# A change to a kernel

A Trainium2 kernel in raw Bass. Each change is traced through the code before it is run; then its result is given, and at the end why.

## The inputs

From the reference program:

~~~python
kernel_name = 'mk_xattn_ffn_d1_seqx_r4_3cb367'
~~~

The reference program's inputs, by name, type and shape:

~~~text
x: float32 [4, 1024, 256]
ctx_768: float32 [4, 77, 192]
mask_BxS2_bf1: bool [4, 77]
L0_xattn_Wq: float32 [256, 256]
L0_xattn_Wk: float32 [192, 256]
L0_xattn_Wv: float32 [192, 256]
L0_xattn_Wo: float32 [256, 256]
L0_ffn_shared_up: float32 [1024, 256]
L0_ffn_shared_gate: float32 [1024, 256]
L0_ffn_shared_down: float32 [256, 1024]
L0_ffn_routed_up: float32 [7, 1024, 256]
L0_ffn_routed_gate: float32 [7, 1024, 256]
L0_ffn_routed_down: float32 [7, 256, 1024]
L0_ffn_router_w: float32 [7, 256]
~~~

## The kernel

This version passes the check below. Parts that the changes do not touch are left out, as marked.

~~~python
import concourse.bass as bass
from concourse import mybir
from contextlib import ExitStack
F32 = mybir.dt.float32
F32R = mybir.dt.float32r
I32 = mybir.dt.int32
U8 = mybir.dt.uint8
BF16 = mybir.dt.bfloat16
ACT = mybir.ActivationFunctionType
ALU = mybir.AluOpType
AX = mybir.AxisListType
P = 128
B, N, D = 4, 1024, 256
M, DC = 77, 192
H, HD = 16, 16
F, E = 1024, 7
TOK = B * N
TILES = TOK // P
TPB_LOG = 3
KT = D // P
HH = H // 2
SC = HH * M
CH = -(-SC // P)
SP_ = CH * P
VW = HD + 1
FIRST_HEAD = [c * P // M for c in range(CH)]
HEADS_IN = [min(HH - 1, (c * P + P - 1) // M) - c * P // M + 1 for c in range(CH)]
HMAX = max(HEADS_IN)
BLK = 256
NBLK = TOK // BLK
FT = F // P
WCOLS = 3 * KT * F
EPS_LN = 1e-5
EPS_TOP = 1e-9
UNROLL = 4
LX = 3
PIECE = WCOLS // TILES
WCH = 1024
NW = WCOLS // WCH
GU_CHUNKS = 2 * KT * F // WCH
VCOLS = CH * HMAX * VW
ARENA = (UNROLL + 4 + KT) * D - KT * (D - P) + 2 * KT * SP_
CONST_COLS = [P, KT * D, KT * D, KT * E, HH, CH * HMAX, P, 2 * E]
CONST_LOADS, CTX_LOADS = 2, 3
ROUTE_AT = 3
def cut(o, n):
    return slice(o, o + n)
def bc(ap, axis, n):
    a = ap.unsqueeze(axis)
    return a.to_broadcast([n if k == axis else s for k, s in enumerate(a.shape)])
def program(nc, x, ctx_w, mask, mask_t, experts, consts, token_no, pads, out):
    xn2_d = nc.dram_tensor("xn2_d", (TOK + P, D), F32, kind="Internal").ap()
    x1_d = nc.dram_tensor("x1_d", (TOK, D), F32, kind="Internal").ap()
    val_d = nc.dram_tensor("val_d", (B * KT, SP_, VW), F32, kind="Internal").ap()
    table_d = nc.dram_tensor("table_d", (E * TOK, 2), I32, kind="Internal").ap()
    with ExitStack() as stack:
        def sb(name, shape, dt=F32):
            return stack.enter_context(nc.sbuf_tensor(name, shape, dt))
        def sem(name):
            return stack.enter_context(nc.semaphore(name))
        def sems(name, n):
            return [sem(f"{name}{k}") for k in range(n)]
# ... lines 63 to 70 left out
        def part(phase, *shape):
            n = 1
            for k in shape:
                n *= k
            o = taken[phase]
            taken[phase] = o + n
            assert taken[phase] <= ARENA
            ap = arena[:, cut(o, n)]
            if len(shape) == 2:
                ap = ap.rearrange("p (a b) -> p a b", a=shape[0])
            return ap
# ... lines 82 to 87 left out
        xin = part("B", 2, D)
        x1b = part("B", 2, D)
# ... lines 90 to 103 left out
        logits = sb("logits", [P, TILES, E])
# ... lines 105 to 116 left out
        def route_part(k):
            return routes[:, cut(k * TILES * E, TILES * E)].rearrange("p (t e) -> p t e", e=E)
        def route_col(k):
            return routes[:, cut(6 * TILES * E + k * TILES, TILES)]
# ... lines 121 to 138 left out
        ps = stack.enter_context(nc.psum_tensor("ps", [P, 8, 512], F32))
        S0, T0, T1, M1, M2 = 0, 4, 5, 6, 7
        XT_BANK, GATE, UP, Y_BANK, RANK = 0, 1, 3, 5, 7
# ... lines 142 to 151 left out
        ld_const, ld_ctx, ld_raw0, ld_pads = sem("ld_const"), sem("ld_ctx"), sem("ld_raw0"), sem("ld_pads")
        dv_zero, st_zero, dv_link, pe_keys, pe_vals, dv_keys = (sem(n) for n in ("dv_zero", "st_zero", "dv_link", "pe_keys", "pe_vals", "dv_keys"))
        dv_valx, st_val, ld_valc, dv_vals, dv_parts, po_lay = (sem(n) for n in ("dv_valx", "st_val", "ld_valc", "dv_vals", "dv_parts", "po_lay"))
        ld_xa, ld_xr = sems("ld_xa", UNROLL), sems("ld_xr", 2)
        st_x1, st_xn2 = sems("st_x1", 2), sems("st_xn2", 2)
        dv_bn1, dv_ag1, dv_bn2, dv_ag2 = (sem(n) for n in ("dv_bn1", "dv_ag1", "dv_bn2", "dv_ag2"))
        po_eps1, po_pow1, po_dev1, po_eps2, po_pow2, po_dev2 = (sem(n) for n in ("po_eps1", "po_pow1", "po_dev1", "po_eps2", "po_pow2", "po_dev2"))
        ac_xn, ac_xn2, po_whi, po_wlo = (sem(n) for n in ("ac_xn", "ac_xn2", "po_whi", "po_wlo"))
        pe_xt, pe_qp, pe_ot, pe_wo, pe_x2t, pe_r = (sem(n) for n in ("pe_xt", "pe_qp", "pe_ot", "pe_wo", "pe_x2t", "pe_r"))
        pe_s, pe_pta, pe_ptb, pe_pv = (sems(n, 2) for n in ("pe_s", "pe_pta", "pe_ptb", "pe_pv"))
        ac_xnt, ac_qt, ac_ont, ac_x2t = (sem(n) for n in ("ac_xnt", "ac_qt", "ac_ont", "ac_x2t"))
        ac_exp, ac_pt = sems("ac_exp", 2), sems("ac_pt", 2)
        dv_max, dv_sub, dv_pt, dv_ql = sems("dv_max", 2), sems("dv_sub", 2), sems("dv_pt", 2), sem("dv_ql")
        dv_rc, dv_norm, dv_x1, dv_l = (sem(n) for n in ("dv_rc", "dv_norm", "dv_x1", "dv_l"))
        dv_shifted, ac_route, dv_masks, pe_rank, dv_pos, dv_counts, st_table = (sem(n) for n in ("dv_shifted", "ac_route", "dv_masks", "pe_rank", "dv_pos", "dv_counts", "st_table"))
        b_xin, b_x1, b_out, b_gather, b_slots_g, b_held, b_add = (sem(n) for n in ("b_xin", "b_x1", "b_out", "b_gather", "b_slots_g", "b_held", "b_add"))
        b_t, b_xhi, b_xlo, b_y, b_ysb = (sem(n) for n in ("b_t", "b_xhi", "b_xlo", "b_y", "b_ysb"))
        b_g, b_u, b_silu, b_h, b_hhi, b_hlo = (sems(n, 4) for n in ("b_g", "b_u", "b_silu", "b_h", "b_hhi", "b_hlo"))
        ld_raw, b_whi, b_wlo = sem("ld_raw"), sem("b_whi"), sem("b_wlo")
        waited = {name: sem(f"{name}_waited") for name in ("DVE", "Pool", "SP")}
        block = stack.enter_context(nc.Block())
        def lay(eng, b, what, halves=range(KT)):
            for h in halves:
                if what == "values":
                    i = eng.tensor_tensor(vals[:, b, h, :].rearrange("p (c j w) -> p c j w", c=CH, j=HMAX),
                                          bc(val_c[:, b, h, :].rearrange("p (c w) -> p c w", c=CH), 2, HMAX),
                                          bc(valsel_s, 3, VW), ALU.mult)
                else:
                    for k_m, keys in ((km_hi, keys_hi), (km_lo, keys_lo)):
                        i = eng.tensor_tensor(keys[:, b, h, :].rearrange("p (h k) -> p h k", h=HH),
                                              bc(k_m[:, h, cut(b * M, M)].bitcast(F32), 1, HH), bc(head_s, 2, M), ALU.mult)
            return i
        def phase_a(eng, step, first, last, with_batch=False):
            batch = lambda f: [f] if with_batch else []
            lo, hi = UNROLL, TILES - UNROLL
            for i in range(first, lo):
                step(i % UNROLL, lambda o, i=i: 0 <= i + o < TILES, lambda o, i=i: i + o, *batch(lambda o, i=i: (i + o) >> TPB_LOG))
            with eng.Fori(lo // UNROLL, hi // UNROLL) as u:
                t = u * UNROLL
                at = {o: eng.snap(t + o, min_val=lo + o, max_val=hi - UNROLL + o)
                      for o in range(-LX - 1, 2 * UNROLL)}
                if with_batch:
                    of_body = eng.snap(u >> 1, min_val=0, max_val=B - 1)
                    before = eng.snap((t - 1) >> TPB_LOG, min_val=0, max_val=B - 1)
                    batches = {-1: before, **{o: of_body for o in range(UNROLL)}}
                for j in range(UNROLL):
                    step(j, lambda o: True, lambda o, j=j: at[j + o], *batch(lambda o, j=j: batches[j + o]))
            for i in range(hi, last + 1):
                step(i % UNROLL, lambda o, i=i: 0 <= i + o < TILES, lambda o, i=i: i + o, *batch(lambda o, i=i: (i + o) >> TPB_LOG))
        def uses(tile, slot, ring):
            return ((tile - slot) >> (ring.bit_length() - 1)) + 1
        def routed(eng, begin, new_expert, finish):
            g = eng.alloc_register(f"{eng.engine.name}_g")
            def next_block(e, b, was, now, v=None):
                n = eng.snap(g, min_val=NBLK + 1, max_val=(E + 1) * NBLK - 1)
                begin(e, b, n, was, now, v)
                eng.reg_add(g, g, 1)
            def blocks(e, par):
                n = eng.value_load(counts[0:1, 0, bass.ds(e, 1)], min_val=1, max_val=NBLK)
                with eng.Fori(0, 3) as q:
                    with eng.If(q * 5 + 1 < n):
                        with eng.Fori(0, 5) as j:
                            b = eng.snap(q * 5 + j + 1, min_val=1, max_val=NBLK - 1)
                            with eng.If(b < n):
                                next_block(e, b, par, par)
                            eng.nop()
                    eng.nop()
            eng.wait_ge(dv_counts, 1)
            begin(0, 0, NBLK, 0, 1, None)
            eng.reg_mov(g, NBLK + 1)
            if new_expert:
                new_expert(0, 1, None)
            blocks(0, 1)
            with eng.Fori(0, (E - 1) // 2) as v:
                v = eng.snap(v, min_val=0, max_val=(E - 1) // 2 - 1)
                for k in range(2):
                    e = eng.snap(v * 2 + (1 + k), min_val=1 + k, max_val=E - 2 + k)
                    next_block(e, 0, 1 - k, k, v)
                    if new_expert:
                        new_expert(e, k, v)
                    blocks(e, k)
            finish(eng.snap(g, min_val=NBLK + E, max_val=(E + 1) * NBLK))
        def apart(eng):
            eng.sem_inc(waited[eng.engine.name], 1)
        def rows(ap, r, n=2):
            return ap[bass.ds(r, n * P), :].rearrange("(t p) d -> p t d", p=P)
        @block.sync
        def _(sp):
            sp.dma_start(consts_s[:], consts).then_inc(ld_const, 16)
            sp.dma_start(token_s[:], token_no).then_inc(ld_const, 16)
            for i in range(UNROLL):
                sp.dma_start(xa[:, i, :], x[cut(i * P, P), :]).then_inc(ld_xa[i], 16)
            sp.dma_start(table_d, pads).then_inc(ld_pads, 16)
            sp.wait_ge(dv_zero, 1)
            sp.dma_start(xn2_d[cut(TOK, P), :], zero[:]).then_inc(st_zero, 16)
            sp.dma_start(out[cut(TOK, P), :], zero[:]).then_inc(st_zero, 16)
            sp.dma_start(val_d[:, SC:, :].rearrange("b r w -> r b w"),
                         zero[0:SP_ - SC, 0:B * KT * VW].rearrange("r (b w) -> r b w", w=VW)).then_inc(st_val, 16)
# ... lines 250 to 256 left out
                         val_d.rearrange("g (c p) w -> p (g c) w", p=P)).then_inc(ld_valc, 16)
            sp.wait_ge(dv_vals, 1)
            sp.dma_start(raw[:], experts[0]).then_inc(ld_raw0, 16)
            def step(s, has, tile):
                if has(-2):
                    sp.wait_ge(dv_x1, tile(-2) + 1)
                if has(0):
                    sp.dma_start(xr[:, s % 2, :], x[bass.ds(tile(0) * P, P), :]).then_inc(ld_xr[s % 2], 16)
                if has(-2):
                    sp.dma_start(x1_d[bass.ds(tile(-2) * P, P), :], x1[:, s % 2, :]).then_inc(st_x1[s % 2], 16)
                    sp.wait_ge(ac_xn2, tile(-2) + 1)
                    sp.dma_start(xn2_d[bass.ds(tile(-2) * P, P), :], xn2[:, s % 2, :]).then_inc(st_xn2[s % 2], 16)
                if has(0) and has(UNROLL):
                    sp.wait_ge(ac_xn, tile(0) + 1)
                    sp.dma_start(xa[:, s, :], x[bass.ds(tile(UNROLL) * P, P), :]).then_inc(ld_xa[s], 16)
            phase_a(sp, step, 0, TILES + 1)
            for k in range(2):
                sp.wait_ge(st_x1[k], 16 * (TILES // 2))
                sp.wait_ge(st_xn2[k], 16 * (TILES // 2))
            sp.wait_ge(st_zero, 32)
            sp.dma_start(xin[:], rows(xn2_d, 0)).then_inc(b_xin, 16)
            sp.dma_start(x1b[:], rows(x1_d, 0)).then_inc(b_x1, 16)
            sp.wait_ge(po_wlo, TILES)
            sp.dma_start(raw[:], experts[1]).then_inc(ld_raw, 16)
            sp.wait_ge(b_t, 1)
            sp.dma_start(xin[:], rows(xn2_d, BLK)).then_inc(b_xin, 16)
            with sp.Fori(1, NBLK - 1) as n:
                n = sp.snap(n, min_val=1, max_val=NBLK - 2)
                sp.wait_ge(b_ysb, n)
                sp.dma_start(rows(out, (n - 1) * BLK), y[:]).then_inc(b_out, 16)
                sp.dma_start(x1b[:], rows(x1_d, n * BLK)).then_inc(b_x1, 16)
                sp.wait_ge(b_t, n + 1)
                sp.dma_start(xin[:], rows(xn2_d, (n + 1) * BLK)).then_inc(b_xin, 16)
            sp.wait_ge(b_ysb, NBLK - 1)
            sp.dma_start(rows(out, (NBLK - 2) * BLK), y[:]).then_inc(b_out, 16)
            sp.dma_start(x1b[:], rows(x1_d, (NBLK - 1) * BLK)).then_inc(b_x1, 16)
            def begin(e, b, g, was, now, v):
                if isinstance(g, int):
                    sp.wait_ge(st_table, 16 * 2 * (TILES - 1))
                    sp.wait_ge(b_add, 32)
                    sp.dma_start(slots_g[:], rows(table_d, 0)).then_inc(b_slots_g, 16)
                    sp.wait_ge(b_ysb, NBLK)
                    sp.dma_start(rows(out, (NBLK - 1) * BLK), y[:]).then_inc(b_out, 16)
                    return
                row = sp.snap(e * TOK + b * BLK, min_val=BLK, max_val=E * TOK - BLK)
                sp.wait_ge(b_gather, (g - NBLK) * 32)
                sp.wait_ge(b_held, g - NBLK)
                sp.dma_start(slots_g[:], rows(table_d, row)).then_inc(b_slots_g, 16)
            def finish(g):
                sp.wait_ge(b_out, 16 * NBLK)
                sp.wait_ge(b_add, (g - NBLK) * 32 + 64)
                apart(sp)
            routed(sp, begin, None, finish)
        @block.gpsimd
        def _(po):
            def deviation(mv, s_eps, s_pow, s_dev, n):
                po.tensor_scalar(mv[:, 1:2], mv[:, 1:2], EPS_LN, None, ALU.add).then_inc(s_eps, 1)
                po.wait_ge(s_eps, n)
                po.tensor_tensor(mv[:, 1:2], mv[:, 1:2], power[:], ALU.pow).then_inc(s_pow, 1)
                po.wait_ge(s_pow, n)
                apart(po)
                po.tensor_scalar(mv[:, 2:3], mv[:, 0:1], mv[:, 1:2], -1.0, ALU.mult, ALU.mult).then_inc(s_dev, 1)
            po.memset(prob[:, :, SC:], 0.0).then_inc(po_lay, 1)
            po.wait_ge(dv_zero, 1)
            def step(s, has, tile):
                if has(-2):
                    po.wait_ge(dv_ag2, tile(-2) + 1)
                    apart(po)
                    deviation(mv2[:, s % 2, :], po_eps2, po_pow2, po_dev2, tile(-2) + 1)
                if has(2):
                    po.wait_ge(dv_ag1, tile(2) + 1)
                    apart(po)
                    deviation(mv1[:, s % 2, :], po_eps1, po_pow1, po_dev1, tile(2) + 1)
                if has(0) and isinstance(tile(0), int) and 1 <= tile(0) < B:
                    if tile(0) == 1:
                        po.wait_ge(dv_parts, 1)
                        po.wait_ge(ld_valc, 16)
                    lay(po, tile(0), "keys")
                    lay(po, tile(0), "values").then_inc(po_lay, 1)
                if has(-2):
                    o = tile(-2) * PIECE
                    if isinstance(o, int) and o == 0:
                        po.wait_ge(ld_raw0, 16)
                    po.tensor_copy(w_hi[0][:, bass.ds(o, PIECE)], raw[:, bass.ds(o, PIECE)]).then_inc(po_whi, 1)
                    po.wait_ge(po_whi, tile(-2) + 1)
                    po.tensor_tensor(w_lo[0][:, bass.ds(o, PIECE)], raw[:, bass.ds(o, PIECE)],
                                     w_hi[0][:, bass.ds(o, PIECE)].bitcast(F32), ALU.subtract).then_inc(po_wlo, 1)
# ... lines 344 to 346 left out
            for t in range(TILES):
                for k in range(2):
                    po.indirect_dma_start(out=table_d, out_offset=bass.IndirectOffsetOnAxis(ap=pos[:, k, t:t + 1], axis=0),
                                          in_=pay[:, k, t, :], in_offset=None).then_inc(st_table if t < TILES - 1 else b_add, 16)
            def add(g, t):
                po.wait_ge(b_ysb, g - 1)
                po.wait_ge(b_add, (g - NBLK) * 32 + 16 * t)
                apart(po)
                po.indirect_dma_start(out=out, out_offset=bass.IndirectOffsetOnAxis(ap=rows_s[:, t:t + 1], axis=0),
                                      in_=y[:, t, :], in_offset=None, compute_op=ALU.add).then_inc(b_add, 16)
            def begin(e, b, g, was, now, v):
                if not isinstance(g, int):
                    add(g, 0)
                po.wait_ge(b_slots_g, (g - NBLK) * 16 + 16)
                po.wait_ge(b_t, g)
                apart(po)
                for t in range(2):
                    po.indirect_dma_start(out=xin[:, t, :], out_offset=None, in_=xn2_d,
                                          in_offset=bass.IndirectOffsetOnAxis(ap=slots_g[:, t, 0:1], axis=0)).then_inc(b_gather, 16)
                if not isinstance(g, int):
                    add(g, 1)
            def finish(g):
                for n in (g, g + 1):
                    for t in range(2):
                        add(n, t)
            def first_expert(e, par, v):
                if v is None:
                    po.wait_ge(b_out, 16 * NBLK)
                    po.wait_ge(st_zero, 32)
            routed(po, begin, first_expert, finish)
        @block.tensor
        def _(pe):
# ... lines 379 to 392 left out
            def transpose_probs(half, chunks):
                for c in chunks:
                    bank, col = (T0, c * P) if c < 3 else (T1, (c - 3) * P)
                    i = nc.tensor.transpose(ps[:, bank, cut(col, P)], prob[:, half, cut(c * P, P)], ident_s)
                i.then_inc((pe_pta if bank == T0 else pe_ptb)[half], 1)
            def of_batch(a, batch, half, columns):
                return a[:, batch, half, columns] if isinstance(batch, int) else a[:, bass.ds(batch, 1), half, columns]
            def attend(half, batch):
                for c in range(CH):
                    n = HEADS_IN[c] * VW
                    i = mm(ps[:, M2, cut((half * HH + FIRST_HEAD[c]) * VW, n)], probT[:, half, cut(c * P, P)],
                           of_batch(vals, batch, half, cut(c * HMAX * VW, n)),
                           start=half == 0 and c == 0, stop=half == 1 and c == CH - 1, skip_group_check=True)
                i.then_inc(pe_pv[half], 1)
            def score(half, batch):
                n = SC // 2
                for q in range(2):
                    for k, (a, b) in enumerate(((qT_hi, keys_hi), (qT_lo, keys_hi), (qT_hi, keys_lo))):
                        i = mm(ps[:, S0 + 2 * half + q, 0:n], a[:, cut(half * P, P)], of_batch(b, batch, half, cut(q * n, n)),
                               start=k == 0, stop=k == 2)
                i.then_inc(pe_s[half], 1)
            def query(half):
                for k in range(KT):
                    i = mm(ps[:, M1, cut(D + half * P, P)], wq_s[:, k, cut(half * P, P)], xnT[:, k, :],
                           start=k == 0, stop=k == KT - 1)
                return i
            def transpose_rows(dst, src):
                for k in range(KT):
                    i = nc.tensor.transpose(dst[:, cut(k * P, P)], src[:, cut(k * P, P)], ident_s)
                return i
            def step(s, has, tile, batch):
                if has(-1):
                    before = batch(-1)
# ... lines 426 to 430 left out
                if has(-LX):
                    pe.wait_ge(ac_xn2, tile(-LX) + 1)
                    if has(0):
                        pe.wait_ge(dv_ql, tile(0) + 1)
                    transpose_rows(ps[:, M1, 0:D], xn2[:, (s - LX) % 2, :]).then_inc(pe_x2t, 1)
                if has(0):
                    now = batch(0)
# ... lines 438 to 445 left out
                if has(-1):
                    if has(-2):
                        pe.wait_ge(dv_x1, tile(-2) + 1)
                    if has(-LX - 1):
                        pe.wait_ge(dv_l, tile(-LX - 1) + 1)
                    if isinstance(before, int) and tile(-1) == 0:
                        pe.wait_ge(dv_vals, 1)
# ... lines 453 to 457 left out
                if has(1):
                    pe.wait_ge(ac_xn, tile(1) + 1)
                    if has(-LX):
                        pe.wait_ge(ac_x2t, tile(-LX) + 1)
                    transpose_rows(ps[:, M1, 0:D], xn[:, (s + 1) % 2, :]).then_inc(pe_xt, 1)
                if has(0):
                    if isinstance(now, int) and tile(0) == 0:
                        pe.wait_ge(dv_keys, 2)
                    score(1, now)
# ... lines 467 to 475 left out
                if has(1):
                    query(1).then_inc(pe_qp, 1)
                if has(-LX):
                    pe.wait_ge(ac_x2t, tile(-LX) + 1)
                    if not has(-1):
                        if has(-LX - 1):
                            pe.wait_ge(dv_l, tile(-LX - 1) + 1)
                            pe.wait_ge(dv_x1, tile(-2) + 1 if has(-2) else TILES)
                    for k in range(KT):
                        last = mm(ps[:, M2, cut(2 * D - 8, E)], xn2T[:, k, :], wr_s[:, k, :],
                                  start=k == 0, stop=k == KT - 1)
                    last.then_inc(pe_r, 1)
                if has(0):
                    if has(-1):
                        pe.wait_ge(ac_ont, tile(-1) + 1)
                    transpose_probs(0, range(3, CH))
                if has(-1):
                    pe.wait_ge(ac_ont, tile(-1) + 1)
                    for k in range(KT):
                        last = mm(ps[:, M2, 0:D], attT[:, k, :], wo_s[:, k, :], start=k == 0, stop=k == KT - 1)
                    last.then_inc(pe_wo, 1)
            phase_a(pe, step, -1, TILES + LX - 1, with_batch=True)
            def transpose_block(g, wait):
                wait()
                if not (isinstance(g, int) and g == 0):
                    pe.wait_ge(b_xlo, g)
                for k in range(KT):
                    for t in range(2):
                        i = nc.tensor.transpose(ps[:, XT_BANK, cut(k * BLK + t * P, P)], xin[:, t, cut(k * P, P)], ident_s)
                i.then_inc(b_t, 1)
            def down(g, par):
                if not (isinstance(g, int) and g == 1):
                    pe.wait_ge(b_ysb, g - 1)
                for p in range(4):
                    pe.wait_ge(b_hhi[p], g)
                    pe.wait_ge(b_hlo[p], g)
                    for t in range(2):
                        for f in (2 * p, 2 * p + 1):
                            o = 2 * KT * F + f * D
                            for n, (a, w) in enumerate(((hid_hi, w_hi), (hid_lo, w_hi), (hid_hi, w_lo))):
                                i = mm(ps[:, Y_BANK + t, 0:D], a[:, f, cut(t * P, P)], w[par][:, cut(o, D)],
                                       start=f == 0 and n == 0, stop=f == FT - 1 and n == 2)
                i.then_inc(b_y, 1)
            def gate_up(g, par):
                pe.wait_ge(b_xlo, g + 1)
                for p in range(4):
                    if p >= 2:
                        pe.wait_ge(b_h[p - 2], g + 1)
                    for m, (bank, ready) in enumerate(((GATE + p % 2, b_g[p]), (UP + p % 2, b_u[p]))):
                        for f in range(2):
                            for k in range(KT):
                                o = (m * KT + k) * F + (2 * p + f) * P
                                for n, (w, a) in enumerate(((w_hi, xT_hi), (w_hi, xT_lo), (w_lo, xT_hi))):
                                    i = mm(ps[:, bank, cut(f * BLK, BLK)], w[par][:, cut(o, P)], a[:, k, :],
                                           start=k == 0 and n == 0, stop=k == KT - 1 and n == 2)
                        i.then_inc(ready, 1)
            def shared(g):
                transpose_block(g, lambda: pe.wait_ge(b_xin, g * 16 + 16))
                if not (isinstance(g, int) and g == 0):
                    down(g, 0)
                gate_up(g, 0)
            pe.wait_ge(po_wlo, TILES)
            for g in range(ROUTE_AT):
                shared(g)
            pe.wait_ge(dv_masks, 1)
            mm(ps[:, RANK, 0:TILES * E], upper_s[:], masks_b[:].rearrange("p t e -> p (t e)"), start=True, stop=False)
            mm(ps[:, RANK, 0:TILES * E], ones_b[:], before_b[:].rearrange("p t e -> p (t e)"), start=False, stop=True)
            mm(ps[:, RANK, cut(TILES * E, E)], ones_b[:], total_b[:], start=True, stop=True).then_inc(pe_rank, 1)
            shared(ROUTE_AT)
            with pe.Fori(ROUTE_AT + 1, NBLK) as g:
                shared(pe.snap(g, min_val=ROUTE_AT + 1, max_val=NBLK - 1))
            def begin(e, b, g, was, now, v):
                transpose_block(g, lambda: pe.wait_ge(b_gather, (g - NBLK) * 32 + 32))
                down(g, was)
                if isinstance(b, int):
                    pe.wait_ge(b_wlo, (e + 1) * NW)
                gate_up(g, now)
            routed(pe, begin, None, lambda g: down(g, 1))
        @block.scalar
        def _(ac):
# ... lines 556 to 559 left out
            def copy(dst, src):
                return nc.scalar.activation(dst, src, ACT.Copy)
            def soften(half, n):
                ac.wait_ge(dv_sub[half], n)
                nc.scalar.activation(prob[:, half, 0:SC], prob[:, half, 0:SC], ACT.Exp, scale=HD ** -0.5).then_inc(ac_exp[half], 1)
            def probs_a(half, n):
                ac.wait_ge(pe_pta[half], n)
                copy(probT[:, half, 0:3 * P], ps[:, T0, 0:3 * P]).then_inc(ac_pt[half], 1)
            def normalise(dst, src, mv):
                return nc.scalar.activation(dst, src, ACT.Identity, bias=mv[:, 2:3], scale=mv[:, 1:2])
            def step(s, has, tile):
                if has(-1):
                    probs_a(1, tile(-1) + 1)
                if has(-LX):
                    ac.wait_ge(pe_x2t, tile(-LX) + 1)
                    copy(xn2T[:].rearrange("p k n -> p (k n)"), ps[:, M1, 0:D]).then_inc(ac_x2t, 1)
                if has(1):
                    ac.wait_ge(pe_xt, tile(1) + 1)
                    copy(xnT[:].rearrange("p k n -> p (k n)"), ps[:, M1, 0:D]).then_inc(ac_xnt, 1)
                if has(0):
                    soften(0, tile(0) + 1)
                if has(-1):
                    ac.wait_ge(pe_ot, tile(-1) + 1)
                    copy(attT[:].rearrange("p k n -> p (k n)"), ps[:, T1, D:2 * D]).then_inc(ac_ont, 1)
                if has(1):
                    ac.wait_ge(pe_qp, tile(1) + 1)
                    copy(qT_hi[:], ps[:, M1, D:2 * D]).then_inc(ac_qt, 1)
                if has(0):
                    soften(1, tile(0) + 1)
                    probs_a(0, tile(0) + 1)
                if has(-2):
                    ac.wait_ge(po_dev2, tile(-2) + 1)
                    if has(-4):
                        ac.wait_ge(pe_x2t, tile(-4) + 1)
                        ac.wait_ge(st_xn2[s % 2], uses(tile(-4), s % 2, 2) * 16)
                    normalise(xn2[:, s % 2, :], x1[:, s % 2, :], mv2[:, s % 2, :]).then_inc(ac_xn2, 1)
                if has(2):
                    ac.wait_ge(po_dev1, tile(2) + 1)
                    if has(0):
                        ac.wait_ge(pe_xt, tile(0) + 1)
                    normalise(xn[:, s % 2, :], xa[:, (s + 2) % UNROLL, :], mv1[:, s % 2, :]).then_inc(ac_xn, 1)
            phase_a(ac, step, -2, TILES + LX - 1)
            def act_block(g, early=None, late=None):
                ac.wait_ge(b_t, g + 1)
                copy(xT_hi[:].rearrange("p k n -> p (k n)"), ps[:, XT_BANK, :]).then_inc(b_xhi, 1)
                if early:
                    early()
                def high(p):
                    ac.wait_ge(b_h[p], g + 1)
                    copy(hid_hi[:, cut(2 * p, 2), :], hid[:, cut(2 * p, 2), :]).then_inc(b_hhi[p], 1)
                for p in range(4):
                    ac.wait_ge(b_g[p], g + 1)
                    if p >= 2:
                        ac.wait_ge(b_h[p - 2], g + 1)
                    nc.scalar.activation(gate[:, p % 2, :], ps[:, GATE + p % 2, :], ACT.Silu).then_inc(b_silu[p], 1)
                    if p:
                        high(p - 1)
                    if late:
                        late(p)
                high(3)
            def high_weights(par, chunks):
                for c in chunks:
                    copy(w_hi[par][:, cut(c * WCH, WCH)], raw[:, cut(c * WCH, WCH)]).then_inc(b_whi, 1)
            def load_raw(at):
                ac.wait_ge(b_wlo, (at - 1) * NW)
                if not isinstance(at, int):
                    at = nc.s_assert_within(at, 0, E, skip_runtime_bounds_check_because="the last body's load is left out")
                ac.dma_start(raw[:], experts[bass.ds(at, 1)].rearrange("a p n -> p (a n)")).then_inc(ld_raw, 16)
            def soften_routes(p):
                if p == 0:
                    ac.wait_ge(dv_shifted, 1)
                    nc.scalar.activation(r_prob, r_prob, ACT.Exp).then_inc(ac_route, 1)
            def first_weights():
                ac.wait_ge(ld_raw, 16)
                high_weights(1, range(NW))
            act_block(0, late=soften_routes)
            act_block(1)
            act_block(2, early=first_weights)
            load_raw(2)
            with ac.Fori(ROUTE_AT, NBLK) as g:
                act_block(ac.snap(g, min_val=ROUTE_AT, max_val=NBLK - 1))
            def begin(e, b, g, was, now, v):
                if not (isinstance(b, int) and b == 0):
                    return act_block(g)
                unless_last = v is not None and now == 1
                def guarded(part):
                    if unless_last:
                        with ac.If(v < (E - 1) // 2 - 1):
                            part()
                        ac.nop()
                    else:
                        part()
                def early():
                    ac.wait_ge(ld_raw, (e + 2) * 16)
                    ac.wait_ge(b_u[3], g)
                    high_weights(was, range(GU_CHUNKS))
                def late(p):
                    if p == 1:
                        def part():
                            ac.wait_ge(b_y, g)
                            high_weights(was, range(GU_CHUNKS, NW))
                        guarded(part)
                act_block(g, early=lambda: guarded(early), late=late)
                if v is None:
                    load_raw(e + 3)
                else:
                    with ac.If(v < (E - 1) // 2 - 1):
                        load_raw(e + 3)
# ... lines 668 to 670 left out
        def _(dv):
            V = nc.vector
            links = [0]
            def link(i):
                links[0] += 1
                i.then_inc(dv_link, 1)
                dv.wait_ge(dv_link, links[0])
# ... lines 678 to 717 left out
            def chunk_values():
                dv.wait_ge(ld_valc, 16)
                lay(V, 0, "values").then_inc(dv_vals, 1)
            def norm_stats(src, stat, mv, s_bn, s_ag, n):
                V.bn_stats(stat, src).then_inc(s_bn, 1)
                dv.wait_ge(s_bn, n)
                apart(dv)
                V.bn_aggr(mv[:, 0:2], stat).then_inc(s_ag, 1)
            def shift(half, n):
                scores = ps[:, cut(S0 + 2 * half, 2), 0:SC // 2].rearrange("p q (h k) -> p q h k", k=M)
                top = smax[:, half, :].rearrange("p (q h) -> p q h", q=2)
                dv.wait_ge(pe_s[half], n)
                V.tensor_reduce(top, scores, AX.X, ALU.max).then_inc(dv_max[half], 1)
                dv.wait_ge(dv_max[half], n)
                V.tensor_tensor(prob[:, half, 0:SC].rearrange("p (q h k) -> p q h k", q=2, k=M), scores,
                                bc(top, 3, M), ALU.subtract).then_inc(dv_sub[half], 1)
            def probs_b(half, n):
                dv.wait_ge(pe_ptb[half], n)
                V.tensor_copy(probT[:, half, 3 * P:], ps[:, T1, 0:2 * P]).then_inc(dv_pt[half], 1)
            def queries_low(n):
                dv.wait_ge(ac_qt, n)
                V.tensor_tensor(qT_lo[:], ps[:, M1, D:2 * D], qT_hi[:].bitcast(F32), ALU.subtract).then_inc(dv_ql, 1)
            def step(s, has, tile):
                if has(-2):
                    n = tile(-2) + 1
                    dv.wait_ge(ld_xr[s % 2], uses(tile(-2), s % 2, 2) * 16)
                    if has(-4):
                        dv.wait_ge(st_x1[s % 2], uses(tile(-4), s % 2, 2) * 16)
                        dv.wait_ge(ac_xn2, tile(-4) + 1)
                    dv.wait_ge(pe_wo, n)
                    if has(-LX - 1):
                        dv.wait_ge(pe_r, tile(-LX - 1) + 1)
                    V.tensor_tensor(x1[:, s % 2, :], ps[:, M2, 0:D], xr[:, s % 2, :], ALU.add).then_inc(dv_x1, 1)
                if has(-LX - 1):
                    if not has(-2):
                        dv.wait_ge(pe_r, tile(-LX - 1) + 1)
                    V.tensor_copy(logits[:, bass.ds(tile(-LX - 1), 1), :].rearrange("p a e -> p (a e)"),
                                  ps[:, M2, cut(2 * D - 8, E)]).then_inc(dv_l, 1)
                if has(-2):
                    dv.wait_ge(dv_x1, n)
                    norm_stats(x1[:, s % 2, :], stat2[:, s % 2, :], mv2[:, s % 2, :], dv_bn2, dv_ag2, n)
                if has(-1):
                    probs_b(1, tile(-1) + 1)
                if has(0):
                    shift(0, tile(0) + 1)
                if has(-1):
                    heads = ps[:, M2, 0:H * VW].rearrange("p (h c) -> p h c", h=H)
                    dv.wait_ge(pe_pv[1], tile(-1) + 1)
                    V.reciprocal(rsum[:], heads[:, :, HD]).then_inc(dv_rc, 1)
                    dv.wait_ge(dv_rc, tile(-1) + 1)
                    V.tensor_tensor(att[:].rearrange("p (h c) -> p h c", h=H), heads[:, :, 0:HD],
                                    bc(rsum[:], 2, HD), ALU.mult).then_inc(dv_norm, 1)
                if has(0):
                    shift(1, tile(0) + 1)
                if has(2):
                    n = tile(2) + 1
                    dv.wait_ge(ld_xa[(s + 2) % UNROLL], uses(tile(2), (s + 2) % UNROLL, UNROLL) * 16)
                    if has(0):
                        dv.wait_ge(ac_xn, tile(0) + 1)
                    norm_stats(xa[:, (s + 2) % UNROLL, :], stat1[:, s % 2, :], mv1[:, s % 2, :], dv_bn1, dv_ag1, n)
                if has(1) and not has(0):
                    key_values()
                if has(1):
                    queries_low(tile(1) + 1)
                if has(0):
                    probs_b(0, tile(0) + 1)
            for i in (-2, -1):
                step(i % UNROLL, lambda o, i=i: 0 <= i + o < TILES, lambda o, i=i: i + o)
            chunk_values()
            phase_a(dv, step, 0, TILES + LX)
            def block_of(g, finish, early=None, late=None):
                dv.wait_ge(b_xhi, g + 1)
                V.tensor_tensor(xT_lo[:].rearrange("p k n -> p (k n)"), ps[:, XT_BANK, :],
                                xT_hi[:].rearrange("p k n -> p (k n)").bitcast(F32), ALU.subtract).then_inc(b_xlo, 1)
                if early:
                    early()
                if finish:
                    finish(g)
                def low(p):
                    dv.wait_ge(b_hhi[p], g + 1)
                    pair = cut(2 * p, 2)
                    V.tensor_tensor(hid_lo[:, pair, :], hid[:, pair, :], hid_hi[:, pair, :].bitcast(F32),
                                    ALU.subtract).then_inc(b_hlo[p], 1)
                for p in range(4):
                    dv.wait_ge(b_silu[p], g + 1)
                    dv.wait_ge(b_u[p], g + 1)
                    V.tensor_tensor(hid[:, cut(2 * p, 2), :].rearrange("p f n -> p (f n)"), gate[:, p % 2, :],
                                    ps[:, UP + p % 2, :], ALU.mult).then_inc(b_h[p], 1)
                    if p:
                        low(p - 1)
                    if late:
                        late(p)
                low(3)
            def end_shared(g):
                dv.wait_ge(b_y, g)
                dv.wait_ge(b_x1, g * 16)
                if not (isinstance(g, int) and g == 1):
                    dv.wait_ge(b_out, g * 16 - 16)
                V.tensor_tensor(y, ps[:, cut(Y_BANK, 2), 0:D], x1b, ALU.add).then_inc(b_ysb, 1)
            def end_routed(g):
                dv.wait_ge(b_y, g)
                dv.wait_ge(b_held, g - NBLK)
                dv.wait_ge(b_add, (g - NBLK) * 32 + 32)
                for t in range(2):
                    V.tensor_scalar(y[:, t, :], ps[:, Y_BANK + t, 0:D], slots_m[:, t, 1:2].bitcast(F32), None, ALU.mult)
                V.tensor_copy(rows_s[:], slots_m[:, :, 0]).then_inc(b_ysb, 1)
            def hold_slots(g):
                dv.wait_ge(b_slots_g, (g - NBLK) * 16 + 16)
                dv.wait_ge(b_ysb, g)
                V.tensor_copy(slots_m[:, :, 0], slots_g[:, :, 0])
                V.tensor_copy(slots_m[:, :, 1].bitcast(F32), slots_g[:, :, 1].bitcast(F32)).then_inc(b_held, 1)
            def end_and_hold(g):
                (end_shared if isinstance(g, int) else end_routed)(g)
                hold_slots(g)
            def low_weights(at, par, chunks):
                for c in chunks:
                    dv.wait_ge(b_whi, (at - 1) * NW + c + 1)
                    V.tensor_tensor(w_lo[par][:, cut(c * WCH, WCH)], raw[:, cut(c * WCH, WCH)],
                                    w_hi[par][:, cut(c * WCH, WCH)].bitcast(F32), ALU.subtract).then_inc(b_wlo, 1)
            rank = bc(expert_s[:, 1, :], 1, TILES)
            def best(top, one):
                link(V.tensor_reduce(top, r_prob, AX.X, ALU.max))
                link(V.tensor_tensor(r_sel, r_prob, bc(top, 2, E), ALU.is_equal))
                link(V.tensor_tensor(r_sel, r_sel, rank, ALU.mult))
                link(V.tensor_reduce(r_a, r_sel, AX.X, ALU.max))
                link(V.tensor_tensor(one, rank, bc(r_a, 2, E), ALU.is_equal))
            def choose_first(p):
                if p == 0:
                    link(V.tensor_reduce(r_a, logits[:], AX.X, ALU.max))
                    V.tensor_tensor(r_prob, logits[:], bc(r_a, 2, E), ALU.subtract).then_inc(dv_shifted, 1)
                if p == 2:
                    dv.wait_ge(ac_route, 1)
                    link(V.tensor_reduce(r_a, r_prob, AX.X, ALU.add))
                    link(V.reciprocal(r_b, r_a))
                    link(V.tensor_tensor(r_prob, r_prob, bc(r_b, 2, E), ALU.mult))
                if p == 3:
                    best(r_p1, r_one)
            def choose_second(p):
                if p == 0:
                    link(V.scalar_tensor_tensor(r_prob, r_one, -2.0, r_prob, ALU.mult, ALU.add))
                    best(r_p2, r_two)
                if p == 1:
                    link(V.tensor_tensor(r_a, r_p1, r_p2, ALU.add))
                    link(V.tensor_scalar(r_a, r_a, EPS_TOP, None, ALU.add))
                    link(V.reciprocal(r_b, r_a))
                    for k, top in enumerate((r_p1, r_p2)):
# ... lines 864 to 869 left out
                    link(i)
                    V.tensor_copy(total_b[:], r_sum[:, TILES - 1, :])
                    V.tensor_tensor(before_b[:], r_sum, masks_b[:], ALU.subtract).then_inc(dv_masks, 1)
            def place():
                dv.wait_ge(pe_rank, 1)
                link(V.tensor_tensor(r_pos, ps[:, RANK, 0:TILES * E].rearrange("p (t e) -> p t e", e=E),
                                     bc(expert_s[:, 0, :], 1, TILES), ALU.add))
                for k, one in enumerate((r_one, r_two)):
                    link(V.tensor_tensor(r_sel, r_pos, one, ALU.mult))
                    link(V.tensor_reduce(r_a, r_sel, AX.X, ALU.add))
                    link(V.tensor_copy(pos[:, k, :], r_a))
                link(V.tensor_scalar(counts[0:1, 1, 0:E], ps[0:1, RANK, cut(TILES * E, E)], float(BLK - 1), None, ALU.add))
                link(V.tensor_single_scalar(counts[0:1, 2, 0:E], counts[0:1, 1, 0:E], BLK.bit_length() - 1, ALU.arith_shift_right))
                V.tensor_scalar(counts[0:1, 0, 0:E], counts[0:1, 2, 0:E], 1, None, ALU.max).then_inc(dv_counts, 1)
                V.tensor_copy(r_a[:, 0:1], r_b[:, 0:1]).then_inc(dv_pos, 1)
            block_of(0, None, late=choose_first)
            block_of(1, end_shared, late=choose_second)
            block_of(2, end_shared, early=lambda: low_weights(1, 1, range(GU_CHUNKS)),
                     late=lambda p: low_weights(1, 1, range(GU_CHUNKS, NW)) if p == 1 else None)
            block_of(ROUTE_AT, end_shared, early=place)
            with dv.Fori(ROUTE_AT + 1, NBLK) as g:
                block_of(dv.snap(g, min_val=ROUTE_AT + 1, max_val=NBLK - 1), end_shared)
            def begin(e, b, g, was, now, v):
                if not (isinstance(b, int) and b == 0):
                    return block_of(g, end_and_hold)
                unless_last = v is not None and now == 1
                def guarded(part):
                    if unless_last:
                        with dv.If(v < (E - 1) // 2 - 1):
                            part()
                        dv.nop()
                    else:
                        part()
                def late(p):
                    if p == 1:
                        guarded(lambda: low_weights(e + 2, was, range(GU_CHUNKS, NW)))
                block_of(g, end_and_hold, early=lambda: guarded(lambda: low_weights(e + 2, was, range(GU_CHUNKS))), late=late)
            def new_expert(e, par, v):
                if v is None:
                    dv.wait_ge(b_out, 16 * NBLK)
            routed(dv, begin, new_expert, end_routed)
def kernel(**inputs):
# ... lines 912 to 914 left out
    def rows_on_partitions(w):
        return w.reshape(-1, P, w.shape[-1]).transpose(1, 0, 2)
    def padded(w):
        return rows_on_partitions(np.concatenate([w, np.zeros((2 * P - DC, w.shape[1]), w.dtype)])).reshape(P, -1)
    def expert(gate, up, down):
        return np.concatenate([rows_on_partitions(w.T).reshape(P, -1) for w in (gate, up, down)], axis=1)
    i = {k: np.asarray(v) for k, v in inputs.items()}
# ... lines 922 to 945 left out
    for name, a in arrays.items():
        feeds[f"in_{name}"] = np.ascontiguousarray(a)
        args.append(nc.dram_tensor(f"in_{name}", a.shape, mybir.dt.from_np(a.dtype), kind="ExternalInput").ap())
    args.append(nc.dram_tensor("out_rows", (TOK + P, D), F32, kind="ExternalOutput").ap())
# ... lines 950 to 953 left out
~~~

## The check

Each version is built for the chip and then run in the instruction-level simulator with its race detector on. The run must end, and the outputs must be finite and agree with the reference within bounds. A version can fail by a data race, a semaphore race, a deadlock, NaN or inf, wrong values, a read of memory that it has not written, or a refusal by the build. The simulator fills memory that was never written with NaN and refuses most reads of bytes that still belong to an earlier tile.

## Change 1, to the kernel above

~~~diff
--- before.py
+++ after.py
@@ -181,11 +181,12 @@
                         i = eng.tensor_tensor(keys[:, b, h, :].rearrange("p (h k) -> p h k", h=HH),
                                               bc(k_m[:, h, cut(b * M, M)].bitcast(F32), 1, HH), bc(head_s, 2, M), ALU.mult)
             return i
+        def peeled(step, i, batch=False):
+            step(i % UNROLL, lambda o: 0 <= i + o < TILES, lambda o: i + o, *([lambda o: (i + o) >> TPB_LOG] if batch else []))
         def phase_a(eng, step, first, last, with_batch=False):
-            batch = lambda f: [f] if with_batch else []
             lo, hi = UNROLL, TILES - UNROLL
             for i in range(first, lo):
-                step(i % UNROLL, lambda o, i=i: 0 <= i + o < TILES, lambda o, i=i: i + o, *batch(lambda o, i=i: (i + o) >> TPB_LOG))
+                peeled(step, i, with_batch)
             with eng.Fori(lo // UNROLL, hi // UNROLL) as u:
                 t = u * UNROLL
                 at = {o: eng.snap(t + o, min_val=lo + o, max_val=hi - UNROLL + o)
@@ -195,9 +196,9 @@
                     before = eng.snap((t - 1) >> TPB_LOG, min_val=0, max_val=B - 1)
                     batches = {-1: before, **{o: of_body for o in range(UNROLL)}}
                 for j in range(UNROLL):
-                    step(j, lambda o: True, lambda o, j=j: at[j + o], *batch(lambda o, j=j: batches[j + o]))
+                    step(j, lambda o: True, lambda o, j=j: at[j + o], *([lambda o, j=j: batches[j + o]] if with_batch else []))
             for i in range(hi, last + 1):
-                step(i % UNROLL, lambda o, i=i: 0 <= i + o < TILES, lambda o, i=i: i + o, *batch(lambda o, i=i: (i + o) >> TPB_LOG))
+                peeled(step, i, with_batch)
         def uses(tile, slot, ring):
             return ((tile - slot) >> (ring.bit_length() - 1)) + 1
         def routed(eng, begin, new_expert, finish):
@@ -269,13 +270,18 @@
                 if has(0) and has(UNROLL):
                     sp.wait_ge(ac_xn, tile(0) + 1)
                     sp.dma_start(xa[:, s, :], x[bass.ds(tile(UNROLL) * P, P), :]).then_inc(ld_xa[s], 16)
-            phase_a(sp, step, 0, TILES + 1)
+            phase_a(sp, step, 0, TILES)
+            sp.wait_ge(ac_xn, TILES)
+            for k in range(2):
+                sp.wait_ge(st_x1[k], 16 * (TILES // 2 - k))
+                sp.wait_ge(st_xn2[k], 16 * (TILES // 2 - k))
+            sp.wait_ge(st_zero, 32)
+            sp.dma_start(xin[:], rows(xn2_d, 0)).then_inc(b_xin, 16)
+            sp.dma_start(x1b[:], rows(x1_d, 0)).then_inc(b_x1, 16)
+            peeled(step, TILES + 1)
             for k in range(2):
                 sp.wait_ge(st_x1[k], 16 * (TILES // 2))
                 sp.wait_ge(st_xn2[k], 16 * (TILES // 2))
-            sp.wait_ge(st_zero, 32)
-            sp.dma_start(xin[:], rows(xn2_d, 0)).then_inc(b_xin, 16)
-            sp.dma_start(x1b[:], rows(x1_d, 0)).then_inc(b_x1, 16)
             sp.wait_ge(po_wlo, TILES)
             sp.dma_start(raw[:], experts[1]).then_inc(ld_raw, 16)
             sp.wait_ge(b_t, 1)
@@ -494,7 +500,7 @@
                     for k in range(KT):
                         last = mm(ps[:, M2, 0:D], attT[:, k, :], wo_s[:, k, :], start=k == 0, stop=k == KT - 1)
                     last.then_inc(pe_wo, 1)
-            phase_a(pe, step, -1, TILES + LX - 1, with_batch=True)
+            phase_a(pe, step, -1, TILES + LX - 2, with_batch=True)
             def transpose_block(g, wait):
                 wait()
                 if not (isinstance(g, int) and g == 0):
@@ -531,11 +537,13 @@
                         i.then_inc(ready, 1)
             def shared(g):
                 transpose_block(g, lambda: pe.wait_ge(b_xin, g * 16 + 16))
-                if not (isinstance(g, int) and g == 0):
-                    down(g, 0)
+                down(g, 0)
                 gate_up(g, 0)
+            transpose_block(0, lambda: pe.wait_ge(b_xin, 16))
+            peeled(step, TILES + LX - 1, batch=True)
             pe.wait_ge(po_wlo, TILES)
-            for g in range(ROUTE_AT):
+            gate_up(0, 0)
+            for g in range(1, ROUTE_AT):
                 shared(g)
             pe.wait_ge(dv_masks, 1)
             mm(ps[:, RANK, 0:TILES * E], upper_s[:], masks_b[:].rearrange("p t e -> p (t e)"), start=True, stop=False)
@@ -598,10 +606,13 @@
                     if has(0):
                         ac.wait_ge(pe_xt, tile(0) + 1)
                     normalise(xn[:, s % 2, :], xa[:, (s + 2) % UNROLL, :], mv1[:, s % 2, :]).then_inc(ac_xn, 1)
-            phase_a(ac, step, -2, TILES + LX - 1)
-            def act_block(g, early=None, late=None):
+            phase_a(ac, step, -2, TILES + LX - 2)
+            def x_high(g):
                 ac.wait_ge(b_t, g + 1)
                 copy(xT_hi[:].rearrange("p k n -> p (k n)"), ps[:, XT_BANK, :]).then_inc(b_xhi, 1)
+            def act_block(g, early=None, late=None):
+                if not (isinstance(g, int) and g == 0):
+                    x_high(g)
                 if early:
                     early()
                 def high(p):
@@ -632,6 +643,8 @@
             def first_weights():
                 ac.wait_ge(ld_raw, 16)
                 high_weights(1, range(NW))
+            x_high(0)
+            peeled(step, TILES + LX - 1)
             act_block(0, late=soften_routes)
             act_block(1)
             act_block(2, early=first_weights)
@@ -782,13 +795,16 @@
                 if has(0):
                     probs_b(0, tile(0) + 1)
             for i in (-2, -1):
-                step(i % UNROLL, lambda o, i=i: 0 <= i + o < TILES, lambda o, i=i: i + o)
+                peeled(step, i)
             chunk_values()
-            phase_a(dv, step, 0, TILES + LX)
-            def block_of(g, finish, early=None, late=None):
+            phase_a(dv, step, 0, TILES + LX - 1)
+            def x_low(g):
                 dv.wait_ge(b_xhi, g + 1)
                 V.tensor_tensor(xT_lo[:].rearrange("p k n -> p (k n)"), ps[:, XT_BANK, :],
                                 xT_hi[:].rearrange("p k n -> p (k n)").bitcast(F32), ALU.subtract).then_inc(b_xlo, 1)
+            def block_of(g, finish, early=None, late=None):
+                if not (isinstance(g, int) and g == 0):
+                    x_low(g)
                 if early:
                     early()
                 if finish:
@@ -843,6 +859,7 @@
                 link(V.tensor_tensor(one, rank, bc(r_a, 2, E), ALU.is_equal))
             def choose_first(p):
                 if p == 0:
+                    dv.wait_ge(dv_l, TILES)
                     link(V.tensor_reduce(r_a, logits[:], AX.X, ALU.max))
                     V.tensor_tensor(r_prob, logits[:], bc(r_a, 2, E), ALU.subtract).then_inc(dv_shifted, 1)
                 if p == 2:
@@ -882,6 +899,8 @@
                 link(V.tensor_single_scalar(counts[0:1, 2, 0:E], counts[0:1, 1, 0:E], BLK.bit_length() - 1, ALU.arith_shift_right))
                 V.tensor_scalar(counts[0:1, 0, 0:E], counts[0:1, 2, 0:E], 1, None, ALU.max).then_inc(dv_counts, 1)
                 V.tensor_copy(r_a[:, 0:1], r_b[:, 0:1]).then_inc(dv_pos, 1)
+            x_low(0)
+            peeled(step, TILES + LX)
             block_of(0, None, late=choose_first)
             block_of(1, end_shared, late=choose_second)
             block_of(2, end_shared, early=lambda: low_weights(1, 1, range(GU_CHUNKS)),
~~~

### Trace

1. Hunks, in order.
- `peeled(step, i, batch)` replaces the inline lambdas of `phase_a`; the loop body keeps its own lambdas.
- SP: `phase_a` ends at TILES = 32 instead of 33. Then come waits on `ac_xn`, reduced `st_x1`/`st_xn2` and `st_zero`, the loads of `xin` and `x1b`, and `peeled(step, 33)`. The full store waits follow.
- PE: `phase_a` ends at 33. `transpose_block(0)` (bank 0) moves before step 34; `po_wlo` and `gate_up(0)` come after it. `shared` always calls `down`.
- ACT: `phase_a` ends at 33; `x_high(0)` runs before step 34.
- DVE: `phase_a` ends at 34; `x_low(0)` runs before step 35. `choose_first` gains `dv.wait_ge(dv_l, TILES)`.

2. Does `peeled` trace the same steps? It passes `i % UNROLL`, `has` and `tile` with `i` as a parameter, and `step` consumes them at once. The batch lambda is passed only by PE, whose `step` takes four arguments. SP, ACT and DVE pass three. In each engine function `step` is defined before its call. The step sets are: SP 0..32 plus 33, PE -1..33 plus 34, ACT -2..33 plus 34, DVE -2, -1, 0..34 plus 35. Nothing is lost or doubled.

3. Are the reduced store counts exact? Step i stores tile i-2 into slot i % 2. After step 32, slot 0 has tiles 0, 2, .., 30: 16 stores, 256. Slot 1 has tiles 1, .., 29: 15 stores, 240. The waits are `16 * (TILES // 2 - k)`: 256 and 240. Tile 31's increments are issued only after these waits, by SP itself, so no foreign increment can fill 240. The Trainium skill's page on DMA says only the full count means all data landed, and these are full counts of everything issued. Rows 0..255 of `xn2_d` and `x1_d` (tiles 0 and 1) are therefore in DRAM before the loads. Tile 31's stores touch rows 3968..4095, disjoint from them.

4. What do `xin` and `x1b` overwrite? They are `part("B", 2, D)` twice: arena columns 0..511 and 512..1023, provided they are the first B parts. The phase A parts are left out (lines 82 to 87). ARENA is 4864 columns and its first term is UNROLL * D = 1024, the size of `xa`, which `sp.wait_ge(ac_xn, TILES)` would fit. The last reads of `xa` are `norm_stats` and `normalise` for tile 31. `ac_xn` = 32 follows `po_dev1` 32, which follows `dv_ag1` 32 and `ld_xa`. If `xa` lies there, both loads are ordered after every access to it.

5. Do the new positions make a cycle? SP reaches `xin` after `dv_x1` 31, `ac_xn2` 31, `ac_xn` 32 and store completions. None needs PE past step 31 or 32, and none needs `b_t`. ACT step 33 normalises tile 31, giving `ac_xn2` 32, before `x_high(0)`. It needs `po_dev2` 32, which DVE step 33 feeds, and `st_xn2[1]` 240, already issued. PE step 33 needs `ac_xn2` 31, `ac_x2t` 31 (ACT step 33), `dv_l` 30 and `dv_x1` 32 (both DVE step 33).
PE then transposes on `b_xin` 16, ACT copies on `b_t` 1, and DVE subtracts on `b_xhi` 1. DVE step 34, before it, waits on `pe_r` 31 from PE step 33. PE step 34 waits on `ac_xn2` 32, then `ac_x2t` 32 from ACT step 34, which needs only `pe_x2t` 32. It also waits on `dv_l` 31 (DVE step 34) and `dv_x1` 32. DVE step 35 needs `pe_r` 32. No cycle among these. SP step 33 needs `dv_x1` 32 and `ac_xn2` 32, both reached.

6. Is bank 0 free at the early transpose? `XT_BANK` = 0 is also `S0`, the scores of half 0. Its last reader is `shift(0, 32)` in DVE step 31. PE step 33 has waited on `dv_x1` 32, whose add waits on `pe_wo` 32. That product needs attention over tile 31's probabilities, hence `dv_sub[0]` 32. The PSUM page's bank rule holds: the DVE read ended before. `transpose_block(0)` writes 4 * 128 = 512 columns, the whole bank that `x_high` copies.

7. Do the peeled steps conflict with the block-0 head? PE step 34 writes bank 6 (`M1`) and bank 7 (`M2`), while ACT and DVE read bank 0. Bank 6's previous reader, the tile 30 copy, closed at `ac_x2t` 31. Bank 7's last reads closed at `dv_l` 31 and `dv_x1` 32. `xn2T` is rewritten by ACT after `pe_x2t` 32; PE completes matmuls in order, so the products of tile 30 are finished.
Bank 0 is rewritten by `transpose_block(1)` after `b_xlo` 1, so both readers are past. `gate_up(0)` uses banks 1..4 after `b_xlo` 1 and `po_wlo` 32; their scores and T0 contents were consumed for tile 31. `down(1)` reaches banks 5 and 6 after `b_hhi` 1, which ACT issues after its step 34 copy. RANK, bank 7, waits on `dv_masks`, after the DVE logits copy.

8. Is `down(g, 0)` in `shared` ever called with 0? The loop is `range(1, ROUTE_AT)`, then 3, then 4 and up. Block 0 goes through `transpose_block(0)` and `gate_up(0, 0)`. ACT and DVE skip only integer 0 in `act_block` and `block_of`, where `x_high(0)` and `x_low(0)` already ran. `b_t`, `b_xhi` and `b_xlo` still count once per block.

9. Are logits complete before routing? The last `tensor_copy` into `logits` is now nearer to `choose_first`. The VectorE page says queue order alone does not make a read after write safe; `dv.wait_ge(dv_l, TILES)` = 32 closes this one.

10. What did the former full store wait also order? `b_xin` 16 used to imply that tile 31's stores had read `x1` and `xn2`. Now the block-0 writes of `xT_hi`, `xT_lo`, `gate` and `hid` have no wait on `st_x1[1]` 256. If any of them shares arena columns with `x1` or `xn2`, that is a race. ARENA holds 4 * D columns that two of `xr`, `x1`, `xn`, `xn2` would fill; which two is in left-out lines. `xr` and `xn` are finished by `dv_x1` 32 and `pe_xt` 32, so with those two nothing collides. `y` is safe either way: the second `xin` load follows the full waits, and `down(1)` follows `transpose_block(1)` on `b_xin` 32.

11. Is `raw` still safe? `experts[1]` waits on `po_wlo` 32, so Pool's reads are done. The second `xin` load waits on `b_t` 1, after PE read the first.

12. Weighing: counts, banks and waits close on the printed lines. The riskiest new access is the early load of `xin`/`x1b` over phase A memory, closed by `sp.wait_ge(ac_xn, TILES)` if `xa` is beneath. The residual doubt is block-0 writes over `x1` or `xn2` during tile 31's stores, which would be a data race. The forecast is a pass.

Verdict before the run: it passes the check (chance of passing: 76 in 100).

### Result

The version passed the check.

## Why change 1 passed

A near version failed with a data race:

~~~text
RaceCondition: Single-core race (core 0)
READ(logits) without proper synchronization with prior op WRITE(logits) which is DVE instruction #518, but this READ is only synchronized with DVE instructions through #517.
Prior Instruction I-5782 : DVE TensorCopy wait:S[pe_r]>=32 out=[dt.float32@logits_set+217:[[224, 128], [1, 7]]] in=[dt.float32@ps_set+4088:[[4096, 128], [1, 7]]]  update:S[dv_l]++1
Current Instruction I-5786 : DVE TensorReduce out=[dt.float32@routes_set+1344:[[1504, 128], [1, 32]]] in=[dt.float32@logits_set:[[224, 128], [7, 32], [1, 7]]] op=AluOpType.max axis=AxisListType.X  update:S[dv_link]++1
~~~

From that version to this one:

~~~diff
--- before.py
+++ after.py
@@ -860,4 +860,5 @@
             def choose_first(p):
                 if p == 0:
+                    dv.wait_ge(dv_l, TILES)
                     link(V.tensor_reduce(r_a, logits[:], AX.X, ALU.max))
                     V.tensor_tensor(r_prob, logits[:], bc(r_a, 2, E), ALU.subtract).then_inc(dv_shifted, 1)
~~~

The place that could most easily break is the read of `logits` in `choose_first`. Its last column set comes from DVE `step` 35, where `V.tensor_copy(logits[:, bass.ds(tile(-LX - 1), 1), :]...` writes tile 31 and increments `dv_l`. The change puts `x_low(0)` ahead of `peeled(step, TILES + LX)`, so nothing on the routing path afterwards makes DVE wait for that copy. The version holds because `dv.wait_ge(dv_l, TILES)` stands before `V.tensor_reduce(r_a, logits[:], ...)`; `dv_l` gets one increment per tile, so 32 means all copies are done.

The near version lacks only that line. Its message names the pair: I-5782, the TensorCopy at `logits_set+217` (217 = 31 * 7, tile 31) with `S[dv_l]++1`, and I-5786, the TensorReduce over all 32 tiles, synchronized only through DVE #517 while the write is #518. The deciding rule is the race detector's, as its message shows: queue order does not order a same-engine read after write on VectorE without a wait or an explicit drain.

In the kernel before the change, `block_of(0)` began with `dv.wait_ge(b_xhi, 1)` after DVE step 35. Its subtraction, which increments `b_xlo`, therefore came after the copy in the DVE queue. `gate_up(0, 0)` on PE waits on `b_xlo` 1, and DVE waits on `b_u[0]` 1 from it before `choose_first(0)`, so the read was synchronized through a DVE instruction later than the copy. In the near version that subtraction comes directly before the copy, which fits the message's "only synchronized with DVE instructions through #517".

On a chip. No chip run of this version is shown, and a pass in the simulator leaves that open.

The trace in hindsight. Step 9 decided it: it named the closer `logits` read, the VectorE rule and the count 32. The early-load order in steps 3 to 5 also stands. Step 4 rested on left-out arena parts, and step 10 on a guess about which tensors fill the arena; the pass settles in the simulator that no race lies there. Step 12 ranked the `xin`/`x1b` load as riskiest, while the near version shows the `logits` read to be the tested one. The counts 256 and 240, 512 columns and 4864 columns recompute.

To carry over. When a peeled last step is moved next to the code that consumes its result on the same VectorE queue, check that a semaphore wait covers that last write; queue order does not.
